# A change to a kernel

A Trainium2 kernel in raw Bass. Each change is traced through the code before it is run; then its result is given, and at the end why.

## The kernel

This version passes the check below. Lines that stand in the diff are not repeated here, as marked.

~~~python
import concourse.bass as bass
from concourse import mybir
from contextlib import ExitStack
TABLES = 39
def build_tower(nc, dense_t, ids, tables, w1_fwd, w1_rev, b1, w2_t, b2, w_top1, b_top1, w_top2,
                b_top2, w_top3, y_out):
    F32, F32R, I32 = mybir.dt.float32, mybir.dt.float32r, mybir.dt.int32
    ALU = mybir.AluOpType
    ACT = mybir.ActivationFunctionType
    AX = mybir.AxisListType.X
    P = 128
    BATCH, FIELDS = ids.shape
    D = tables[0].shape[1]
    S = b1.shape[0]
    BLOCKS = BATCH // P
    TILES = 4
    STEPS_PER_BLOCK = D // TILES
# ... lines 18 to 42 stand in the diff
    DENSE = dense_t.shape[0]
    ctx = ExitStack()
    with ctx:
        def sb(name, shape, dt=F32):
            return ctx.enter_context(nc.sbuf_tensor(name, shape, dt))
        def pb(name, shape):
            return ctx.enter_context(nc.psum_tensor(name, shape, F32))
        def sem(name):
            return ctx.enter_context(nc.semaphore(name))
        ids_sb = sb("ids_sb", [P, BLOCKS * FIELDS], I32)
# ... lines 53 to 60 stand in the diff
        w1r = sb("w1r", [KR, KT, S])
        w1s = sb("w1s", [KR, KT, S])
        w2 = sb("w2", [S, FIELDS * S])
        w2_hi = sb("w2_hi", [S, FIELDS * S], F32R)
        w2_lo = sb("w2_lo", [S, FIELDS * S], F32R)
        b1c = sb("b1c", [S, 1])
        b2r = sb("b2r", [P, S])
# ... lines 68 to 77 stand in the diff
        p1_t = sb("p1_t", [S, BATCH])
        p2_n = sb("p2_n", [P, BLOCKS, S])
        p2_t = sb("p2_t", [S, BATCH])
        dense = sb("dense", [DENSE, BATCH])
        wt1 = sb("wt1", [P, 2, HID1])
        wt1_dense = sb("wt1_dense", [DENSE, HID1])
        wt2 = sb("wt2", [P, C1, HID2])
        wt3 = sb("wt3", [P, C2])
        bt1 = sb("bt1", [P, C1])
        bt2 = sb("bt2", [P, C2])
        hid1 = sb("hid1", [P, C1, BATCH])
        hid2 = sb("hid2", [P, C2, BATCH])
# ... lines 90 to 96 stand in the diff
        w2_in = sem("w2_in")
        bias_in = sem("bias_in")
        mlp_in = sem("mlp_in")
        ones_set = sem("ones_set")
        ident_set = sem("ident_set")
        ids_staged = sem("ids_staged")
        rows_in = sem("rows_in")
        x0_ready = sem("x0_ready")
# ... lines 105 to 113 stand in the diff
        lo_done = sem("lo_done")
        p1_done = sem("p1_done")
        ya_full = sem("ya_full")
        yv_full = sem("yv_full")
        prod_done = sem("prod_done")
        added = sem("added")
        macs = sem("macs")
# ... lines 121 to 126 stand in the diff
        p2t_set = sem("p2t_set")
        h1_full = sem("h1_full")
        h1_set = sem("h1_set")
        h2_full = sem("h2_full")
        h2_set = sem("h2_set")
        y_full = sem("y_full")
        y_set = sem("y_set")
        y_stored = sem("y_stored")
        def x0_scalar(i, q, m):
            return x0[:, bass.ds(i * STEP_X0 + (m * TILES + q), 1)]
        def w2_cols(w, g, n):
            return w[:, GM * g * S:(GM * g + n) * S]
        block = ctx.enter_context(nc.Block())
        @block.sync
# ... lines 141 to 147 stand in the diff
                             src[0:full, :].rearrange("(t p) s -> p t s", p=KR)).then_inc(w1_in, 16)
# ... lines 149 to 154 stand in the diff
            sp.dma_start(wt2[:], w_top2.rearrange("(k p) n -> p k n", p=P)).then_inc(mlp_in, 16)
# ... lines 156 to 161 stand in the diff
        @block.gpsimd
        def _(pool):
            def stage_ids(blk):
                nc.gpsimd.tensor_copy(ids_blk[:], ids_sb[:, bass.ds(blk * FIELDS, FIELDS)]).then_inc(ids_staged, 1)
                pool.wait_ge(ids_staged, blk + 1)
            def gather(fields):
                for f in fields:
                    nc.gpsimd.indirect_dma_start(
                        out=rows[:, f * D:(f + 1) * D], out_offset=None, in_=tables[f],
# ... lines 171 to 198 stand in the diff
                    pool.wait_ge(x0_ready, (blk + 1) * STEPS_PER_BLOCK)
                    stage_ids(blk + 1)
                for k in range(STEPS_PER_BLOCK):
                    for q in range(TILES):
                        add_tile(blk * STEPS_PER_BLOCK + k, q)
                        if gathers and k < GATHER_STEPS:
                            f = (k * TILES + q) * per_tile
                            gather(range(min(f, FIELDS), min(f + per_tile, FIELDS)))
                    if gathers and k == GATHER_STEPS - 1:
                        spread_x0(blk + 1)
            pool.wait_ge(ids_in, 16)
            stage_ids(0)
            gather(range(FIELDS))
            nc.gpsimd.memset(ones[:], 1.0).then_inc(ones_set, 1)
            pool.wait_ge(ones_set, 1)
            nc.gpsimd.affine_select(out=ident[:], in_=ones[:], compare_op=ALU.is_equal, fill=0.0, base=0,
                                    pattern=[[-1, P]], channel_multiplier=1).then_inc(ident_set, 1)
            spread_x0(0)
            block_of_steps(0, True)
# ... lines 218 to 264 stand in the diff
                out = bank[:, 0:n * S]
                hi, lo = x1_hi[:, q * P:(q + 1) * P], x1_lo[:, q * P:(q + 1) * P]
                nc.tensor.matmul(out, hi, w2_cols(w2_hi, g, n), start=True, stop=False)
                nc.tensor.matmul(out, hi, w2_cols(w2_lo, g, n), start=False, stop=False)
                nc.tensor.matmul(out, lo, w2_cols(w2_hi, g, n), start=False, stop=True).then_inc(full, 1)
            def step(i, last):
                for q in range(TILES):
                    if q == 0:
                        pe.wait_ge(lo_done, i * 2 + 1)
                    if q == TILES - 1:
# ... lines 275 to 290 stand in the diff
            with nc.tensor.Fori(1, STEPS - 1) as i:
                step(i, False)
            step(STEPS - 1, True)
# ... lines 294 to 327 stand in the diff
                    act.wait_ge(lo_done, i * 2)
                    act.wait_ge(p1_done, i)
                nc.scalar.activation(x1[:], x1_ps[:], ACT.Relu, bias=b1c[:, 0:1]).then_inc(x1_done, 1)
            def split_hi(i, part):
                cols = slice(0, NS - P) if part == 0 else slice(NS - P, NS)
                act.wait_ge(x1_done, i + 1)
                if not (isinstance(i, int) and i == 0):
                    act.wait_ge(ya_full, i * (TILES * NA) - (NA if part == 0 else 0))
                nc.scalar.copy(x1_hi[:, cols], x1[:, cols]).then_inc(hi_done, 1)
            def products(i, q, k):
# ... lines 338 to 373 stand in the diff
            step(0, False)
            with nc.scalar.Fori(1, STEPS - 1) as i:
# ... lines 376 to 405 stand in the diff
                nc.vector.tensor_tensor(x1_lo[:, cols], x1[:, cols], x1_hi[:, cols], ALU.subtract).then_inc(lo_done, 1)
            def sum_x1(i):
                dve.wait_ge(x1_done, i + 1)
                nc.vector.tensor_reduce(p1[:, bass.ds(i * P, P)], x1[:].rearrange("s (q b) -> s b q", b=P),
                                        AX, ALU.add).then_inc(p1_done, 1)
            def mac_group(i, q, k):
                g, n = V_GROUPS[k]
                tile = i * TILES + q
# ... lines 414 to 420 stand in the diff
                    if op == 0:
                        nc.vector.scalar_tensor_tensor(out=half, in0=y, scalar=x, in1=b2r[:], op0=ALU.mult,
                                                       op1=ALU.add).then_inc(macs, 1)
                    elif op == 1:
                        nc.vector.tensor_scalar(half, y, x, None, ALU.mult).then_inc(macs, 1)
                    else:
                        dve.wait_ge(macs, tile * V_OPS + (op - 1))
                        nc.vector.scalar_tensor_tensor(out=half, in0=y, scalar=x, in1=half, op0=ALU.mult,
# ... lines 429 to 451 stand in the diff
                    else:
                        dve.wait_ge(p2_done, tile)
                        nc.vector.scalar_tensor_tensor(out=out, in0=total[:], scalar=0.0, in1=out, op0=ALU.max,
# ... lines 455 to 472 stand in the diff
            dve.wait_ge(w1_in, 16 * 4)
            nc.vector.tensor_tensor(w1s[:, 0:KT - 1, :], w1f[:, 0:KT - 1, :], w1r[:, 0:KT - 1, :],
                                    ALU.add).then_inc(w1_fold, 1)
            dve.wait_ge(w1_fold, 1)
            nc.vector.tensor_copy(w1s[0:FIELDS, 0, :], w1f[0:FIELDS, 0, :])
            nc.vector.tensor_tensor(w1s[0:k_rows[-1], KT - 1, :], w1f[0:k_rows[-1], KT - 1, :],
                                    w1r[0:k_rows[-1], KT - 1, :], ALU.add).then_inc(w1_fold, 1)
# ... lines 480 to 494 stand in the diff
                                    p1[:].rearrange("s (k j b) -> s k b j", k=BLOCKS, b=P),
                                    AX, ALU.add).then_inc(p_sums, 1)
            dve.wait_ge(p2_done, STEPS * TILES)
            nc.vector.tensor_reduce(p2_n[:], p2[:].rearrange("p (k j s) -> p k s j", k=BLOCKS, s=S),
                                    AX, ALU.add).then_inc(p_sums, 1)
def kernel(**inputs):
    import numpy as np
    import concourse.bacc as bacc
    from concourse import mybir as mb
    from concourse.bass_utils import run_bass_kernel_spmd
    fields = TABLES
    shifts = (fields + 1) // 2
    m = np.tile(np.arange(fields), shifts)
    far = (m + np.repeat(np.arange(shifts), fields)) % fields
    w1 = np.asarray(inputs["L0_rec_W1"])
    def columns(a):
        return np.asarray(a).reshape(-1, 128).T
    arrays = {
        "dense_t": np.asarray(inputs["dense_ctx"]).T,
        "ids": inputs["ids"],
        **{f"tbl_{f}": inputs[f"tbl_{f}"] for f in range(fields)},
        "w1_fwd": w1[:, m, far].T,
        "w1_rev": w1[:, far, m].T,
        "b1": inputs["L0_rec_b1"],
        "w2_t": np.asarray(inputs["L0_rec_W2"]).transpose(1, 2, 0).reshape(128, -1),
        "b2": inputs["L0_rec_b2"],
        "w_top1": inputs["W_top1"], "b_top1": columns(inputs["b_top1"]),
        "w_top2": inputs["W_top2"], "b_top2": columns(inputs["b_top2"]),
        "w_top3": columns(inputs["W_top3"]),
    }
    arrays = {k: np.ascontiguousarray(a) for k, a in arrays.items()}
    batch = arrays["ids"].shape[0]
    nc = bacc.Bacc("TRN2", target_bir_lowering=False, num_devices=1)
    aps = {k: nc.dram_tensor(k, a.shape, mb.dt.from_np(a.dtype), kind="ExternalInput").ap() for k, a in arrays.items()}
    tables = [aps.pop(f"tbl_{f}") for f in range(fields)]
    y_out = nc.dram_tensor("y_out", (batch, 1), mb.dt.float32, kind="ExternalOutput").ap()
    build_tower(nc, tables=tables, y_out=y_out, **aps)
    result = run_bass_kernel_spmd(nc, [arrays], core_ids=[0])
    return result.results[0]["y_out"]
~~~

## The check

Each version is built for the chip and then run in the instruction-level simulator with its race detector on. The run must end, and the outputs must be finite and agree with the reference within bounds. A version can fail by a data race, a semaphore race, a deadlock, NaN or inf, wrong values, a read of memory that it has not written, or a refusal by the build. The simulator fills memory that was never written with NaN and refuses most reads of bytes that still belong to an earlier tile.

## Change 1, to the kernel above

~~~diff
--- before.py
+++ after.py
@@ -18,25 +18,34 @@
     STEPS = BLOCKS * STEPS_PER_BLOCK
     SHIFTS = (FIELDS + 1) // 2
     PAIRS = FIELDS * SHIFTS
-    KT = -(-PAIRS // P)
-    KR = 112
+    KS = P // FIELDS
+    KR = KS * FIELDS
+    KT = -(-SHIFTS // KS)
     k_rows = [min(KR, PAIRS - KR * t) for t in range(KT)]
     WIDE = FIELDS + SHIFTS - 1
-    STEP_X0 = WIDE * TILES
-    FD = FIELDS * TILES
+    STEP_X0 = FIELDS * TILES
     NS = TILES * P
+    PAIR = 2
     GM = 4
-    groups = [(g, min(GM, FIELDS - GM * g)) for g in range(-(-FIELDS // GM))]
-    NG = len(groups)
-    V_GROUPS, A_GROUPS = groups[0::2], groups[1::2]
+    KINDS = "AVAVAAVAAV"
+    NG = len(KINDS)
+    groups = [(g, min(GM, FIELDS - GM * g)) for g in range(NG)]
+    V_GROUPS = [x for x in groups if KINDS[x[0]] == "V"]
+    A_GROUPS = [x for x in groups if KINDS[x[0]] == "A"]
     NV, NA = len(V_GROUPS), len(A_GROUPS)
     V_OPS = sum(n for _, n in V_GROUPS)
-    ADDS = NA - 1
-    V_RING, A_RING = 2, 4
-    PROD_RING = 4
-    assert (TILES * NV) % V_RING == 0 and (TILES * NA) % A_RING == 0 and (TILES * NA) % PROD_RING == 0
-    Z_CHUNKS = 5
-    ZS = SHIFTS // Z_CHUNKS
+    ADDS = NA - 2
+    V_RING, A_RING = 4, 3
+    assert (TILES * NV) % V_RING == 0 and (TILES * NA) % A_RING == 0
+    assert GM * NG >= FIELDS and all(n == GM for _, n in A_GROUPS)
+    T_AT = 1
+    X0T_AT = 3
+    PAIRS_AT = [17 + 2 * t for t in range(KT)]
+    L1_AT = [19 + 2 * t for t in range(KT)]
+    RELU_AT = L1_AT[-1] + 2
+    LO_AT = RELU_AT + 2
+    P1_AT = 11
+    FINISH_AT = [1, 3, 4, 6, 8]
     GATHER_STEPS = 3
     HID1, HID2 = w_top1.shape[1], w_top2.shape[1]
     C1, C2 = HID1 // P, HID2 // P
@@ -53,8 +62,12 @@
         ids_blk = sb("ids_blk", [P, FIELDS], I32)
         rows = sb("rows", [P, FIELDS * D])
         x0 = sb("x0", [P, STEPS * STEP_X0])
-        pairs = sb("pairs", [P, PAIRS * TILES])
-        pairs_t = sb("pairs_t", [KR, KT, NS])
+        x0_step = sb("x0_step", [P, STEP_X0])
+        x0_t = sb("x0_t", [PAIR * FIELDS, TILES // PAIR, P])
+        scratch = nc.dram_tensor("x0_scratch", (WIDE, NS), F32, kind="Internal").ap()
+        near = sb("near", [KR, NS])
+        far = sb("far", [KR, KT, NS])
+        pairs = sb("pairs", [KR, KT, NS])
         ident = sb("ident", [P, P])
         ones = sb("ones", [P, P])
         w1f = sb("w1f", [KR, KT, S])
@@ -68,10 +81,10 @@
         x1 = sb("x1", [S, NS])
         x1_hi = sb("x1_hi", [S, NS], F32R)
         x1_lo = sb("x1_lo", [S, NS], F32R)
-        prod = sb("prod", [P, PROD_RING, GM * S])
+        prod = sb("prod", [P, NA, GM * S])
         psum_g = sb("psum_g", [P, 2, GM * S])
         acc = sb("acc", [P, 2, 2 * S])
-        fold = sb("fold", [P, 2 * S])
+        fold = sb("fold", [P, GM * S])
         total = sb("total", [P, S])
         p1 = sb("p1", [S, STEPS * P])
         p2 = sb("p2", [P, STEPS * S])
@@ -90,7 +103,6 @@
         y_sb = sb("y_sb", [1, BATCH])
         yv = [pb(f"yv{i}", [P, GM * S]) for i in range(V_RING)]
         ya = [pb(f"ya{i}", [P, GM * S]) for i in range(A_RING)]
-        pt = pb("pt", [P, NS])
         x1_ps = pb("x1_ps", [P, NS])
         ids_in = sem("ids_in")
         w1_in = sem("w1_in")
@@ -105,9 +117,12 @@
         w1_fold = sem("w1_fold")
         w2_hi_set = sem("w2_hi_set")
         w2_lo_set = sem("w2_lo_set")
+        x0_staged = sem("x0_staged")
+        x0t_full = sem("x0t_full")
+        x0t_set = sem("x0t_set")
+        scratch_in = sem("scratch_in")
+        factors_in = sem("factors_in")
         pairs_done = sem("pairs_done")
-        pt_full = sem("pt_full")
-        pt_read = sem("pt_read")
         l1_done = sem("l1_done")
         x1_done = sem("x1_done")
         hi_done = sem("hi_done")
@@ -121,6 +136,7 @@
         fold_a = sem("fold_a")
         fold_b = sem("fold_b")
         fold_c = sem("fold_c")
+        fold_d = sem("fold_d")
         p2_done = sem("p2_done")
         p_sums = sem("p_sums")
         p2t_full = sem("p2t_full")
@@ -141,7 +157,6 @@
         def _(sp):
             sp.dma_start(ids_sb[:].rearrange("p (k f) -> p k f", f=FIELDS),
                          ids.rearrange("(k p) f -> p k f", p=P)).then_inc(ids_in, 16)
-            sp.dma_start(w2[:], w2_t).then_inc(w2_in, 16)
             full = KR * (KT - 1)
             for dst, src in ((w1f, w1_fwd), (w1r, w1_rev)):
                 sp.dma_start(dst[:, 0:KT - 1, :],
@@ -149,6 +164,7 @@
                 sp.dma_start(dst[0:k_rows[-1], KT - 1, :], src[full:PAIRS, :]).then_inc(w1_in, 16)
             sp.dma_start(b1c[:], b1.rearrange("(s a) -> s a", a=1)).then_inc(bias_in, 16)
             sp.dma_start(b2r[:], b2.partition_broadcast(P)).then_inc(bias_in, 16)
+            sp.dma_start(w2[:], w2_t).then_inc(w2_in, 16)
             sp.dma_start(dense[:], dense_t).then_inc(mlp_in, 16)
             sp.dma_start(wt1[:], w_top1[0:2 * P, :].rearrange("(k p) n -> p k n", p=P)).then_inc(mlp_in, 16)
             sp.dma_start(wt1_dense[:], w_top1[2 * P:2 * P + DENSE, :]).then_inc(mlp_in, 16)
@@ -156,6 +172,30 @@
             sp.dma_start(wt3[:], w_top3).then_inc(mlp_in, 16)
             sp.dma_start(bt1[:], b_top1).then_inc(mlp_in, 16)
             sp.dma_start(bt2[:], b_top2).then_inc(mlp_in, 16)
+            def spread_factors(i, counts):
+                transposed, loaded, multiplied, written = counts
+                sp.wait_ge(x0t_set, transposed)
+                if not (isinstance(i, int) and i == 0):
+                    sp.wait_ge(factors_in, loaded)
+                for r in range(PAIR):
+                    to = scratch.rearrange("f (j r b) -> f j r b", r=PAIR, b=P)[:, :, r, :]
+                    of = x0_t[r * FIELDS:(r + 1) * FIELDS]
+                    sp.dma_start(to[0:FIELDS], of).then_inc(scratch_in, 16)
+                    sp.dma_start(to[FIELDS:WIDE], of[0:WIDE - FIELDS]).then_inc(scratch_in, 16)
+                if not (isinstance(i, int) and i == 0):
+                    sp.wait_ge(pairs_done, multiplied)
+                sp.wait_ge(scratch_in, written)
+                for j in range(KS):
+                    part = slice(j * FIELDS, (j + 1) * FIELDS)
+                    n = len(range(j, SHIFTS, KS))
+                    src = bass.AP(scratch.tensor, j * NS, [[NS, FIELDS], [KS * NS, n], [1, NS]])
+                    sp.dma_start(near[part, :], scratch[0:FIELDS, :]).then_inc(factors_in, 16)
+                    sp.dma_start(far[part, 0:n, :], src).then_inc(factors_in, 16)
+            def counts(i):
+                return i + 1, i * (32 * KS), i * KT, i * (32 * PAIR) + 32 * PAIR
+            spread_factors(0, counts(0))
+            with nc.sync.Fori(1, STEPS) as i:
+                spread_factors(i, [nc.sync.snap(c) for c in counts(i)])
             sp.wait_ge(y_set, 1)
             sp.dma_start(y_out.rearrange("b a -> a b"), y_sb[:]).then_inc(y_stored, 16)
             sp.wait_ge(y_stored, 16)
@@ -171,28 +211,24 @@
                         in_offset=bass.IndirectOffsetOnAxis(ap=ids_blk[:, f:f + 1], axis=0)).then_inc(rows_in, 16)
             def spread_x0(blk):
                 pool.wait_ge(rows_in, (blk + 1) * (16 * FIELDS))
-                src = rows[:].rearrange("p (f k t) -> p k f t", k=STEPS_PER_BLOCK, t=TILES)
                 n = STEPS_PER_BLOCK * STEP_X0
-                dst = x0[:, bass.ds(blk * n, n)].rearrange("p (k f t) -> p k f t", k=STEPS_PER_BLOCK, t=TILES)
-                for k in range(STEPS_PER_BLOCK):
-                    nc.gpsimd.tensor_copy(dst[:, k, 0:FIELDS], src[:, k])
-                    last = nc.gpsimd.tensor_copy(dst[:, k, FIELDS:WIDE], src[:, k, 0:WIDE - FIELDS])
-                last.then_inc(x0_ready, STEPS_PER_BLOCK)
+                nc.gpsimd.tensor_copy(
+                    x0[:, bass.ds(blk * n, n)].rearrange("p (k f t) -> p k f t", k=STEPS_PER_BLOCK, t=TILES),
+                    rows[:].rearrange("p (f k t) -> p k f t", k=STEPS_PER_BLOCK, t=TILES)
+                ).then_inc(x0_ready, STEPS_PER_BLOCK)
             def add_tile(i, q):
                 tile = i * TILES + q
+                out = psum_g[:, q % 2, :]
                 for j in range(ADDS):
-                    n = A_GROUPS[j + 1][1] * S
-                    slot = (q * NA + j + 1) % PROD_RING
-                    out = psum_g[:, q % 2, 0:n]
                     pool.wait_ge(prod_done, tile * NA + (j + 2))
                     if j == 0:
                         if not (isinstance(i, int) and i == 0 and q < 2):
                             pool.wait_ge(fold_a, tile - 1)
-                        before = prod[:, (q * NA) % PROD_RING, 0:n]
+                        before = prod[:, 0, :]
                     else:
                         pool.wait_ge(added, tile * ADDS + j)
                         before = out
-                    nc.gpsimd.tensor_tensor(out, before, prod[:, slot, 0:n], ALU.add).then_inc(added, 1)
+                    nc.gpsimd.tensor_tensor(out, before, prod[:, j + 1, :], ALU.add).then_inc(added, 1)
             def block_of_steps(blk, gathers):
                 per_tile = -(-FIELDS // (GATHER_STEPS * TILES))
                 if gathers:
@@ -218,47 +254,37 @@
             with nc.gpsimd.Fori(1, BLOCKS - 1) as blk:
                 block_of_steps(blk, True)
             block_of_steps(BLOCKS - 1, False)
-        def pt_at(t):
-            return 2 * t + 1
-        def l1_at(t):
-            return 2 * t + 4
-        def next_step_work(q, g):
-            pos = (q - 1) * NG + g
-            if q in (1, 2):
-                return [("pt", t) for t in range(KT) if pt_at(t) == pos] + \
-                       [("l1", t) for t in range(KT) if l1_at(t) == pos]
-            return []
         @block.tensor
         def _(pe):
-            def transpose_pairs(i, t):
-                pe.wait_ge(pairs_done, (i + 1) * Z_CHUNKS)
-                if not (isinstance(i, int) and i == 0 and t == 0):
-                    pe.wait_ge(pt_read, i * KT + t)
+            def transpose_x0(i):
+                pe.wait_ge(x0_staged, i + 1)
+                if not (isinstance(i, int) and i == 0):
+                    pe.wait_ge(x1_done, i)
+                n = PAIR * FIELDS
+                for j in range(TILES // PAIR):
+                    last = nc.tensor.transpose(x1_ps[0:n, j * P:(j + 1) * P], x0_step[:, j * n:(j + 1) * n], ident[:])
+                last.then_inc(x0t_full, 1)
+            def layer1(i, t):
+                pe.wait_ge(pairs_done, i * KT + (t + 1))
+                if t == 0:
+                    pe.wait_ge(x0t_set, i + 1)
                 n = k_rows[t]
-                src = pairs[:].rearrange("p (k t) -> p t k", t=TILES)
-                for q in range(TILES):
-                    last = nc.tensor.transpose(pt[0:n, q * P:(q + 1) * P], src[:, q, KR * t:KR * t + n], ident[:])
-                last.then_inc(pt_full, 1)
-            def layer1(i, t):
-                pe.wait_ge(pt_read, i * KT + (t + 1))
-                if t == 0 and not (isinstance(i, int) and i == 0):
-                    pe.wait_ge(x1_done, i)
-                n = k_rows[t]
-                last = nc.tensor.matmul(x1_ps[:], w1s[0:n, t, :], pairs_t[0:n, t, :],
+                last = nc.tensor.matmul(x1_ps[:], w1s[0:n, t, :], pairs[0:n, t, :],
                                         start=(t == 0), stop=(t == KT - 1))
                 if t == KT - 1:
                     last.then_inc(l1_done, 1)
             def layer2(i, q, g, n):
                 tile = i * TILES + q
-                k = g // 2
                 static = isinstance(i, int)
-                if g % 2 == 0:
+                if KINDS[g] == "V":
+                    k = V_GROUPS.index((g, n))
                     if not (static and tile * NV + k < V_RING):
                         back = k - V_RING
                         done = sum(m for _, m in V_GROUPS[:back % NV + 1]) + (back // NV) * V_OPS
                         pe.wait_ge(macs, tile * V_OPS + done)
                     bank, full = yv[(q * NV + k) % V_RING], yv_full
                 else:
+                    k = A_GROUPS.index((g, n))
                     if not (static and tile * NA + k < A_RING):
                         pe.wait_ge(prod_done, tile * NA + (k - A_RING + 1))
                     bank, full = ya[(q * NA + k) % A_RING], ya_full
@@ -275,16 +301,16 @@
                         pe.wait_ge(lo_done, i * 2 + 2)
                     for g, n in groups:
                         layer2(i, q, g, n)
-                        for kind, t in ([] if last else next_step_work(q, g)):
-                            (transpose_pairs if kind == "pt" else layer1)(i + 1, t)
+                        at = q * NG + g
+                        if not last and at == T_AT:
+                            transpose_x0(i + 1)
+                        if not last and at in L1_AT:
+                            layer1(i + 1, L1_AT.index(at))
             pe.wait_ge(ident_set, 1)
+            transpose_x0(0)
+            pe.wait_ge(w1_fold, 2)
             for t in range(KT):
-                transpose_pairs(0, t)
-                if t == 0:
-                    pe.wait_ge(w1_fold, 2)
-                if t > 0:
-                    layer1(0, t - 1)
-            layer1(0, KT - 1)
+                layer1(0, t)
             pe.wait_ge(w2_hi_set, 1)
             pe.wait_ge(w2_lo_set, 1)
             step(0, False)
@@ -294,34 +320,40 @@
             pe.wait_ge(mlp_in, 16 * 7)
             pe.wait_ge(p_sums, 2)
             for k in range(BLOCKS):
-                last = nc.tensor.transpose(pt[:, k * P:(k + 1) * P], p2_n[:, k, :], ident[:])
+                last = nc.tensor.transpose(x1_ps[:, k * P:(k + 1) * P], p2_n[:, k, :], ident[:])
             last.then_inc(p2t_full, 1)
             for c in range(C1):
                 cols = slice(c * P, (c + 1) * P)
-                nc.tensor.matmul(ya[c][:], wt1[:, 0, cols], p1_t[:], start=True, stop=False)
-                nc.tensor.matmul(ya[c][:], wt1_dense[:, cols], dense[:], start=False, stop=False)
+                nc.tensor.matmul(yv[c][:], wt1[:, 0, cols], p1_t[:], start=True, stop=False)
+                nc.tensor.matmul(yv[c][:], wt1_dense[:, cols], dense[:], start=False, stop=False)
                 pe.wait_ge(p2t_set, 1)
-                nc.tensor.matmul(ya[c][:], wt1[:, 1, cols], p2_t[:], start=False, stop=True).then_inc(h1_full, 1)
+                nc.tensor.matmul(yv[c][:], wt1[:, 1, cols], p2_t[:], start=False, stop=True).then_inc(h1_full, 1)
             for k in range(C1):
                 pe.wait_ge(h1_set, k + 1)
                 for c in range(C2):
-                    last = nc.tensor.matmul(yv[c][:], wt2[:, k, c * P:(c + 1) * P], hid1[:, k, :],
+                    last = nc.tensor.matmul(ya[c][:], wt2[:, k, c * P:(c + 1) * P], hid1[:, k, :],
                                             start=(k == 0), stop=(k == C1 - 1))
                     if k == C1 - 1:
                         last.then_inc(h2_full, 1)
             for k in range(C2):
                 pe.wait_ge(h2_set, k + 1)
-                last = nc.tensor.matmul(x1_ps[0:1, :], wt3[:, k:k + 1], hid2[:, k, :],
+                last = nc.tensor.matmul(ya[C2][0:1, :], wt3[:, k:k + 1], hid2[:, k, :],
                                         start=(k == 0), stop=(k == C2 - 1))
             last.then_inc(y_full, 1)
         @block.scalar
         def _(act):
-            def copy_pairs(i, t):
-                act.wait_ge(pt_full, i * KT + (t + 1))
-                if t == 0 and not (isinstance(i, int) and i == 0):
-                    act.wait_ge(l1_done, i)
-                n = k_rows[t]
-                nc.scalar.copy(pairs_t[0:n, t, :], pt[0:n, :]).then_inc(pt_read, 1)
+            def stage_x0(i):
+                act.wait_ge(x0_ready, i + 1)
+                if not (isinstance(i, int) and i == 0):
+                    act.wait_ge(x0t_full, i)
+                nc.scalar.copy(x0_step[:].rearrange("p (t f) -> p f t", t=TILES),
+                               x0[:, bass.ds(i * STEP_X0, STEP_X0)].rearrange("p (f t) -> p f t", t=TILES)
+                               ).then_inc(x0_staged, 1)
+            def copy_x0t(i):
+                act.wait_ge(x0t_full, i + 1)
+                if not (isinstance(i, int) and i == 0):
+                    act.wait_ge(scratch_in, i * (32 * PAIR))
+                nc.scalar.copy(x0_t[:].rearrange("p j b -> p (j b)"), x1_ps[0:PAIR * FIELDS, 0:TILES // PAIR * P]).then_inc(x0t_set, 1)
             def relu_x1(i):
                 act.wait_ge(l1_done, i + 1)
                 if not (isinstance(i, int) and i == 0):
@@ -338,36 +370,36 @@
                 g, n = A_GROUPS[k]
                 tile = i * TILES + q
                 act.wait_ge(ya_full, tile * NA + (k + 1))
-                if not (isinstance(i, int) and tile * NA + k < PROD_RING):
-                    back = k - PROD_RING
-                    act.wait_ge(added, tile * ADDS + ((back // NA) * ADDS + max(back % NA, 1)))
+                if not (isinstance(i, int) and tile == 0):
+                    if k <= ADDS:
+                        act.wait_ge(added, (tile - 1) * ADDS + max(k, 1))
+                    else:
+                        act.wait_ge(fold_a, tile)
                 bank = ya[(q * NA + k) % A_RING]
-                slot = (q * NA + k) % PROD_RING
                 for j in range(n):
-                    last = nc.scalar.activation(prod[:, slot, j * S:(j + 1) * S], bank[:, j * S:(j + 1) * S],
+                    last = nc.scalar.activation(prod[:, k, j * S:(j + 1) * S], bank[:, j * S:(j + 1) * S],
                                                 ACT.Copy, scale=x0_scalar(i, q, GM * g + j))
                 last.then_inc(prod_done, 1)
             def step(i, last):
-                act.wait_ge(x0_ready, i + 1)
+                if not last:
+                    stage_x0(i + 1)
                 for q in range(TILES):
-                    for g, _n in groups:
-                        if g % 2:
-                            products(i, q, g // 2)
-                        if not last:
-                            for kind, t in next_step_work(q, g):
-                                if kind == "pt":
-                                    copy_pairs(i + 1, t)
-                            if (q, g) == (2, 7):
-                                relu_x1(i + 1)
-                            if (q, g) == (3, 1):
-                                split_hi(i + 1, 0)
-                            if (q, g) == (3, NG - 1):
-                                split_hi(i + 1, 1)
+                    for g, n in groups:
+                        if KINDS[g] == "A":
+                            products(i, q, A_GROUPS.index((g, n)))
+                        at = q * NG + g
+                        if not last and at == X0T_AT:
+                            copy_x0t(i + 1)
+                        if not last and at == RELU_AT:
+                            relu_x1(i + 1)
+                            split_hi(i + 1, 0)
+                if not last:
+                    split_hi(i + 1, 1)
+            stage_x0(0)
+            copy_x0t(0)
             act.wait_ge(w2_in, 16)
             nc.scalar.copy(w2_hi[:], w2[:]).then_inc(w2_hi_set, 1)
             act.wait_ge(bias_in, 32)
-            for t in range(KT):
-                copy_pairs(0, t)
             relu_x1(0)
             split_hi(0, 0)
             split_hi(0, 1)
@@ -376,30 +408,26 @@
                 step(i, False)
             step(STEPS - 1, True)
             act.wait_ge(p2t_full, 1)
-            nc.scalar.copy(p2_t[:], pt[:]).then_inc(p2t_set, 1)
+            nc.scalar.copy(p2_t[:], x1_ps[:]).then_inc(p2t_set, 1)
             act.wait_ge(mlp_in, 16 * 7)
             for c in range(C1):
                 act.wait_ge(h1_full, c + 1)
-                nc.scalar.activation(hid1[:, c, :], ya[c][:], ACT.Relu, bias=bt1[:, c:c + 1]).then_inc(h1_set, 1)
+                nc.scalar.activation(hid1[:, c, :], yv[c][:], ACT.Relu, bias=bt1[:, c:c + 1]).then_inc(h1_set, 1)
             for c in range(C2):
                 act.wait_ge(h2_full, c + 1)
-                nc.scalar.activation(hid2[:, c, :], yv[c][:], ACT.Relu, bias=bt2[:, c:c + 1]).then_inc(h2_set, 1)
+                nc.scalar.activation(hid2[:, c, :], ya[c][:], ACT.Relu, bias=bt2[:, c:c + 1]).then_inc(h2_set, 1)
             act.wait_ge(y_full, 1)
-            nc.scalar.copy(y_sb[:], x1_ps[0:1, :]).then_inc(y_set, 1)
+            nc.scalar.copy(y_sb[:], ya[C2][0:1, :]).then_inc(y_set, 1)
         @block.vector
         def _(dve):
-            def multiply_pairs(i, c):
-                if c == 0:
-                    dve.wait_ge(x0_ready, i + 1)
+            def multiply_pairs(i, t):
+                if t == 0:
+                    dve.wait_ge(factors_in, i * (32 * KS) + 32 * KS)
                     if not (isinstance(i, int) and i == 0):
-                        dve.wait_ge(pt_full, i * KT)
-                near = x0[:, bass.ds(i * STEP_X0, FD)]
-                far = x0[:, bass.ds(i * STEP_X0 + c * ZS * TILES, FD)]
-                part = list(near.ap[0])
-                near = bass.AP(near.tensor, near.offset, [part, [0, ZS], [1, FD]])
-                far = bass.AP(far.tensor, far.offset, [part, [TILES, ZS], [1, FD]])
-                out = pairs[:, c * ZS * FD:(c + 1) * ZS * FD].rearrange("p (z f) -> p z f", z=ZS)
-                nc.vector.tensor_tensor(out, near, far, ALU.mult).then_inc(pairs_done, 1)
+                        dve.wait_ge(l1_done, i)
+                n = k_rows[t]
+                nc.vector.tensor_tensor(pairs[0:n, t, :], near[0:n, :], far[0:n, t, :],
+                                        ALU.mult).then_inc(pairs_done, 1)
             def split_lo(i, part):
                 cols = slice(0, NS - P) if part == 0 else slice(NS - P, NS)
                 dve.wait_ge(hi_done, i * 2 + (part + 1))
@@ -414,7 +442,7 @@
                 dve.wait_ge(yv_full, tile * NV + (k + 1))
                 bank = yv[(q * NV + k) % V_RING]
                 for j in range(n):
-                    op = GM * k + j
+                    op = sum(m for _, m in V_GROUPS[:k]) + j
                     half = acc[:, q % 2, (op % 2) * S:(op % 2 + 1) * S]
                     y = bank[:, j * S:(j + 1) * S]
                     x = x0_scalar(i, q, GM * g + j)
@@ -429,23 +457,27 @@
                                                        op1=ALU.add).then_inc(macs, 1)
             def finish_tile(i, q, part):
                 tile = i * TILES + q
+                begun = isinstance(i, int) and tile == 0
                 if part == 0:
                     dve.wait_ge(added, (tile + 1) * ADDS)
-                    if not (isinstance(i, int) and tile == 0):
-                        dve.wait_ge(fold_c, tile)
-                    g = psum_g[:, q % 2, :]
-                    nc.vector.tensor_tensor(fold[:], g[:, 0:2 * S], g[:, 2 * S:4 * S], ALU.add).then_inc(fold_a, 1)
+                    dve.wait_ge(prod_done, (tile + 1) * NA)
+                    if not begun:
+                        dve.wait_ge(fold_d, tile)
+                    nc.vector.tensor_tensor(fold[:], psum_g[:, q % 2, :], prod[:, NA - 1, :], ALU.add).then_inc(fold_a, 1)
                 if part == 1:
                     dve.wait_ge(fold_a, tile + 1)
-                    dve.wait_ge(macs, (tile + 1) * V_OPS)
-                    nc.vector.tensor_tensor(fold[:], fold[:], acc[:, q % 2, :], ALU.add).then_inc(fold_b, 1)
+                    nc.vector.tensor_tensor(fold[:, 0:2 * S], fold[:, 0:2 * S], fold[:, 2 * S:4 * S], ALU.add).then_inc(fold_b, 1)
                 if part == 2:
                     dve.wait_ge(fold_b, tile + 1)
-                    if not (isinstance(i, int) and tile == 0):
-                        dve.wait_ge(p2_done, tile)
-                    nc.vector.tensor_tensor(total[:], fold[:, 0:S], fold[:, S:2 * S], ALU.add).then_inc(fold_c, 1)
+                    dve.wait_ge(macs, (tile + 1) * V_OPS)
+                    nc.vector.tensor_tensor(fold[:, 0:2 * S], fold[:, 0:2 * S], acc[:, q % 2, :], ALU.add).then_inc(fold_c, 1)
                 if part == 3:
                     dve.wait_ge(fold_c, tile + 1)
+                    if not begun:
+                        dve.wait_ge(p2_done, tile)
+                    nc.vector.tensor_tensor(total[:], fold[:, 0:S], fold[:, S:2 * S], ALU.add).then_inc(fold_d, 1)
+                if part == 4:
+                    dve.wait_ge(fold_d, tile + 1)
                     out = p2[:, bass.ds(i * S, S)]
                     if q == 0:
                         nc.vector.tensor_scalar(out, total[:], 0.0, None, ALU.max).then_inc(p2_done, 1)
@@ -455,18 +487,21 @@
                                                        op1=ALU.add).then_inc(p2_done, 1)
             def step(i, first, last):
                 for q in range(TILES):
-                    for k in range(NV):
-                        mac_group(i, q, k)
-                        if k >= 1:
+                    for g, n in groups:
+                        if KINDS[g] == "V":
+                            mac_group(i, q, V_GROUPS.index((g, n)))
+                        at = q * NG + g
+                        if g in FINISH_AT:
+                            part = FINISH_AT.index(g)
                             if q > 0:
-                                finish_tile(i, q - 1, k - 1)
+                                finish_tile(i, q - 1, part)
                             elif not first:
-                                finish_tile(i - 1, TILES - 1, k - 1)
-                        if q == 0 and not last:
-                            multiply_pairs(i + 1, k)
-                        if (q, k) == (1, 0):
+                                finish_tile(i - 1, TILES - 1, part)
+                        if at == P1_AT:
                             sum_x1(i)
-                        if (q, k) == (3, 1) and not last:
+                        if not last and at in PAIRS_AT:
+                            multiply_pairs(i + 1, PAIRS_AT.index(at))
+                        if not last and at == LO_AT:
                             split_lo(i + 1, 0)
                 if not last:
                     split_lo(i + 1, 1)
@@ -480,15 +515,15 @@
             dve.wait_ge(w2_hi_set, 1)
             nc.vector.tensor_tensor(w2_lo[:], w2[:], w2_hi[:], ALU.subtract).then_inc(w2_lo_set, 1)
             dve.wait_ge(bias_in, 32)
-            for c in range(Z_CHUNKS):
-                multiply_pairs(0, c)
+            for t in range(KT):
+                multiply_pairs(0, t)
             split_lo(0, 0)
             split_lo(0, 1)
             step(0, True, False)
             with nc.vector.Fori(1, STEPS - 1) as i:
                 step(i, False, False)
             step(STEPS - 1, False, True)
-            for part in range(4):
+            for part in range(len(FINISH_AT)):
                 finish_tile(STEPS - 1, TILES - 1, part)
             dve.wait_ge(p1_done, STEPS)
             nc.vector.tensor_reduce(p1_t[:].rearrange("s (k b) -> s k b", b=P),
~~~

### Trace

1. The diff, hunk by hunk.
   - Constants: KS=128//39=3, KR=117, KT=ceil(20/3)=7, k_rows=117 six times then 780-702=78, STEP_X0=156. KINDS gives A={0,2,4,5,7,8} and V={1,3,6,9}, so NA=6, NV=4, V_OPS=4+4+4+3=15, ADDS=4, V_RING=4, A_RING=3.
   - Buffers: `x0_step`, `x0_t`, DRAM `scratch`, `near`, `far` and `pairs` (now transposed) appear; `pairs_t` and bank `pt` go; `prod` has 6 slots and `fold` 512 columns.
   - Semaphores: x0_staged, x0t_full, x0t_set, scratch_in, factors_in and fold_d appear; pt_full and pt_read go.
   - SP: `w2` load moved; `spread_factors` added.
   - Pool: one copy in `spread_x0`; `add_tile` indexes `prod` directly.
   - PE: `transpose_x0`, new `layer1` waits, A/V choice through KINDS, the final MLP on other banks.
   - ACT: `stage_x0`, `copy_x0t`, new waits in `products`, moved relu and splits.
   - DVE: new `multiply_pairs`, `op` numbering, five-part `finish_tile`, new positions.

2. PSUM. yv 4 + ya 3 + x1_ps 1 = 8 banks. The MLP head uses yv[c] for C1 (the old ring ya held 4) and ya[c] for C2, then ya[C2]. The old yv ring of 2 bounds C2 at 2, so ya[2] exists.

3. SBUF. Growth is +5552 (pair buffers), +4096 (prod), +1024 (fold), minus 304 bytes per step for x0. That is small or negative; the total cannot be formed from the shapes printed.

4. Factor contents. `x0_step` column t*39+f; transpose j takes columns 78j..78j+77, so row r*39+f of x1_ps holds field f of tile 2j+r. `scratch` column is j*256+r*128+b, the same tile order. Rows 39..57 repeat fields 0..18. `src` for j reads row f+3z+j, with n=7,7,6; the largest row is 38+19=57, inside 58. Weight row 117t+39j+f is shift 3t+j, field f, so they match. For t=6 only rows 0..77 are read, which j=0 and 1 have filled with n=7. No unwritten byte is read.

5. SP handshakes. Per step scratch_in rises by 4*16=64 and factors_in by 6*16=96. Step i waits factors_in 96i before rewriting scratch, pairs_done 7i before rewriting near/far, and scratch_in 64i+64 before loading. Step 0: 1, 0, 0, 64. Step 1: 2, 96, 7, 128. Each `scratch_in` and `factors_in` value is the sum of every DMA issued on that semaphore so far, so no partial completions can fill it. The Trainium skill ("DMA: Bandwidth & Descriptors") orders a dependent DMA only by the full completion count, and that is what is waited for. `copy_x0t(i)` waits scratch_in 64i before overwriting `x0_t`.

6. x1_ps shared by transposes and layer 1. `transpose_x0(i+1)` waits x1_done i+1, which is relu of step i. `layer1(i+1,0)` waits x0t_set i+2. Relu waits l1_done. Every ACT/PE hand-over of the bank is guarded. Layer 1 starts with start=True over all 512 columns, replacing the transposes.

7. Removed x0_ready waits. ACT gets x0_ready in `stage_x0`. DVE gets it through x0_staged, x0t_full, x0t_set, factors_in. Both precede the scalars of that step.

8. prod and psum_g. For tile T, slots 0..4 wait added 4(T-1)+max(k,1): add j=0 reads slots 0 and 1, add j reads slot j+1. Slot 5 waits fold_a T, whose instruction reads prod slot 5 of T-1. psum_g[q%2] waits fold_a T-1. `fold` waits fold_d T. These agree with the readers.

9. PE rings. V with k=0: back=-4 gives done=4-15=-11, so macs 15(T-1)+4. V with k=3: macs 15T. A with k=0: prod_done 6T-2, product k=3 of the tile before. Correct.

10. Could a cycle arise? ACT stages at the step's start; PE transposes at 1; ACT copies at 3; SP loads; DVE multiplies at 17..29; PE layer 1 at 19..31; ACT relu at 33. Each producer sits before its consumer. At a block's end `stage_x0` needs the next block's x0, which Pool spreads after k=2, from products already past. No cycle is seen provided a block has at least four steps; D is not printed.

11. `split_hi` is unchanged, but its meaning depends on which group is last:
   `act.wait_ge(ya_full, i * (TILES * NA) - (NA if part == 0 else 0))`.
   It guards `x1_hi` against PE reads `hi, lo = x1_hi[:, q * P:(q + 1) * P], ...` of the previous step. Before the change `A_GROUPS = groups[1::2]` ended in g=9, the last group PE runs in a tile. Now g=9 is V and increments yv_full; the last A group is g=8.

12. Part 0, call `split_hi(i+1, 0)`: ya_full 24(i+1)-6 covers tile 2 up to g=8, position 28. Is g=9 of tile 2, position 29, covered? The preceding `relu_x1(i+1)` waits l1_done i+2, incremented by the layer-1 matmul at position 31. The skill page on TensorE says matmuls start and complete in program order, so position 29 is finished. This part closes.

13. Part 1, call `split_hi(i+1, 1)` at the step's end, with i=0: waits x1_done 2 and ya_full 24. ya_full reaches 24 at position 38 (q=3, g=8). PE then issues position 39, q=3, g=9, V: three matmuls, two with `x1_hi[:, 384:512]` as stationary operand, incrementing yv_full to 16. ACT writes exactly x1_hi columns 384:512 of step 1.

14. Does anything else order them? ACT's earlier waits in tile 3 are ya_full, added and fold_a 3 at most (DVE position 31), plus l1_done 2 (position 31). hi_done and x1_done are ACT's own. None comes from PE position 39 or from DVE work after yv_full 16. ACT's four activations for g=8 lie in between, which gives time but no edge. PE at position 39 waits macs 45, so a slow DVE could even delay it past ACT's copy, in which case new values would be used for the old step.

15. The low half is fine: `split_lo(i+1, 1)` follows DVE's g=9 macs, which waited yv_full. Only x1_hi is open. It recurs at every step but the last.

16. Remaining places. The head's reuse of x1_ps follows p_sums, behind all macs, products and folds. Operands start at partition 0 for every engine instruction; partitions 39 and 78 appear only in DMAs.

17. Weighing. No build refusal, deadlock or value fault follows from the printed lines. The write of x1_hi[:, 384:512] by ACT against the PE read in group 9 of tile 3 has no ordering on any schedule, first at the end of step 0. The race detector should report it; wrong numbers would be only a timing-dependent consequence.

Verdict before the run: it fails with a data race (chance of passing: 6 in 100).

### Result

The version failed with a data race.

~~~text
RaceCondition: Single-core race (core 0)
WRITE(x1_hi) without proper synchronization with prior op READ(x1_hi) which is PE instruction #137, but this WRITE is only synchronized with PE instructions through #135.
Prior Instruction I-1617 :  PE Matmult out=[dt.float32@yv3_set:[[512, 128], [1, 384]]] in=[dt.float32r@w2_lo_set+4608:[[4992, 128], [1, 384]], dt.float32r@x1_hi_set+384:[[512, 128], [1, 128]]] start_tensor_calc=False stop_tensor_calc=False tile_size=(128, 128) tile_position=(0, 0) 
Current Instruction I-2289 : ACT TensorCopy wait:S[ya_full]>=24 out=[dt.float32r@x1_hi_set+384:[[512, 128], [1, 128]]] in=[dt.float32@x1_set+384:[[512, 128], [1, 128]]]  update:S[hi_done]++1
~~~

## Trying a fix

Steps 13 and 14 found it: the WRITE is ACT's copy to `x1_hi` from column 384, waiting `S[ya_full]>=24`; the READ is PE #137, group 9's `w2_lo` matmul into `yv3`; ordering stops at #135, group 8's last. The wait must count `yv_full` with `NV`.

~~~diff
--- before.py
+++ after.py
@@ -365,5 +365,5 @@
                 act.wait_ge(x1_done, i + 1)
                 if not (isinstance(i, int) and i == 0):
-                    act.wait_ge(ya_full, i * (TILES * NA) - (NA if part == 0 else 0))
+                    act.wait_ge(yv_full, i * (TILES * NV) - (NV if part == 0 else 0))
                 nc.scalar.copy(x1_hi[:, cols], x1[:, cols]).then_inc(hi_done, 1)
             def products(i, q, k):
~~~

At i=1 the waits become `yv_full` 12 and 16, raised after group 9 of tiles 2 and 3. PE order puts every earlier read of `x1_hi` before them. ACT has issued all its products by part 1, and PE position 39 needs macs 45, which DVE reaches without that copy, so no cycle arises. No buffer or count grows. The remaining risk is a later fault, for instance at a block boundary, hidden by this early stop. Chance of passing: 90 in 100.

The patched version passed the check.

The run confirms that both parts of the `x1_hi` copy are now ordered and that the run ends; it was not run on a chip. This cures the fault, giving up only the overlap of part 1 with group 9. "must" is too strong: a wait for `macs` 60 would also order the copy. "every earlier read of `x1_hi`" fails at 12: tile 3's reads come later, on columns part 0 leaves alone.

## Why change 1 failed

A count stands for a finished tile only if the last group in issue order raises it, or work ordered after that group does. In the passing kernel `A_GROUPS = groups[1::2]` contained g=9 and NA was 5, so `ya_full` 20 meant just that. The Trainium skill's overview says engines synchronize only through semaphores, so the hazard is real on a chip too. Whether timing would expose it is not run.

The trace in hindsight. The forecast was right, and steps 11 and 13 decided it. Step 14 is false in "a slow DVE could even delay it past ACT's copy". ACT's g=8 product in tile 3 waits `fold_a` 3. DVE issues that fold after `mac_group` for tile 3, k=0, whose op 2 waits `macs` 3*15+1 = 46. So `macs` 45 is already met before ACT's copy, and only PE's own lag keeps the hazard open. Step 14's list of ACT's waits in tile 3 is also incomplete: `relu_x1(1)` waits `lo_done` 2 and `p1_done` 1 as well, but both are raised before group 9 of tile 3 and order nothing more. The passing run of the patched version also settles, for the shapes of the check, what steps 3 and 10 left open: the buffers fit and no deadlock arises.

To carry over. When work groups are reassigned between engines with separate completion semaphores, recheck every wait that used one of those counts as "the whole tile is finished": the semaphore must be one that the last group in issue order increments, or one raised by work ordered after it, unless another wait already orders the access, as `l1_done` did for part 0.
